# Causal masking of the attention probabilities moved to the Pool engine, with a four-slot exponential ring and the residual loaded straight into the accumulator

A Trainium2 kernel in raw Bass, reviewed for correctness before it was run.

## The reference

~~~python
import numpy as np
import jax
import jax.numpy as jnp
def _softmax(x, axis=-1):
    return jax.nn.softmax(x, axis=axis)
def _gelu(x):
    return jax.nn.gelu(x, approximate=True)
def _silu(x):
    return jax.nn.silu(x)
def _sigmoid(x):
    return jax.nn.sigmoid(x)
def _layernorm(x, axis=-1, eps=1e-05):
    m = jnp.mean(x, axis=axis, keepdims=True)
    v = jnp.var(x, axis=axis, keepdims=True)
    return (x - m) / jnp.sqrt(v + eps)
def _scatter_add(tgt, idx, src, axis=0):
    return tgt.at[idx].add(src)
def _segment_sum(src, seg, n):
    return jax.ops.segment_sum(src, seg, n)
kernel_name = 'mk_seq_preln_d1_jaxref_r4_3fe075'
def setup_inputs(seed: int=0):
    np.random.seed(seed)
    _w = jnp.asarray
    def _L0_attn_setup():
        import math
        import jax, jax.numpy as jnp
        import numpy as np
        HIDDEN = 256
        NUM_HEADS = 16
        NUM_QUERIES = 2
        NUM_Q_HEADS = NUM_HEADS * NUM_QUERIES
        HEAD_DIM = 64
        Q_DIM = NUM_Q_HEADS * HEAD_DIM
        KV_DIM = NUM_HEADS * HEAD_DIM
        BATCH, SEQ = (4, 256)
        def _alibi_slopes(num_heads: int) -> np.ndarray:
            closest_pow2 = 2 ** int(math.floor(math.log2(num_heads)))
            base = 2.0 ** (-2.0 ** (-(math.log2(closest_pow2) - 3)))
            powers = np.arange(1, closest_pow2 + 1, dtype=np.float32)
            slopes = base ** powers
            if closest_pow2 != num_heads:
                extra_base = 2.0 ** (-2.0 ** (-(math.log2(2 * closest_pow2) - 3)))
                extra_powers = np.arange(1, 2 * (num_heads - closest_pow2) + 1, 2, dtype=np.float32)
                slopes = np.concatenate([slopes, extra_base ** extra_powers])
            return slopes[:num_heads].astype(np.float32)
        ALIBI_SLOPES = jnp.asarray(_alibi_slopes(NUM_Q_HEADS))
        key = jax.random.key(seed)
        k1, k2, k3 = jax.random.split(key, 3)
        inputs = jax.random.normal(k1, (BATCH, SEQ, HIDDEN), dtype=jnp.float32)
        W_qkv = jax.random.normal(k2, (HIDDEN, Q_DIM + 2 * KV_DIM), dtype=jnp.float32) * (1.0 / math.sqrt(HIDDEN))
        W_out = jax.random.normal(k3, (Q_DIM, HIDDEN), dtype=jnp.float32) * (1.0 / math.sqrt(Q_DIM))
        return {'inputs': inputs, 'W_qkv': W_qkv, 'W_out': W_out}
    _L0_attn_in = _L0_attn_setup()
    def _L0_ffn_setup():
        import jax, jax.numpy as jnp
        import numpy as np
        D_MODEL, D_FF, RANK = (256, 1024, 64)
        B, S = (4, 1024)
        key = jax.random.key(seed)
        ks = jax.random.split(key, 7)
        return {'x': jax.random.normal(ks[0], (B, S, D_MODEL), dtype=jnp.float32), 'U1': jax.random.normal(ks[1], (D_MODEL, RANK), dtype=jnp.float32) * 0.02, 'V1': jax.random.normal(ks[2], (RANK, D_FF), dtype=jnp.float32) * 0.02, 'b1': jnp.zeros((D_FF,), dtype=jnp.float32), 'U2': jax.random.normal(ks[3], (D_FF, RANK), dtype=jnp.float32) * 0.02, 'V2': jax.random.normal(ks[4], (RANK, D_MODEL), dtype=jnp.float32) * 0.02, 'b2': jnp.zeros((D_MODEL,), dtype=jnp.float32)}
    _L0_ffn_in = _L0_ffn_setup()
    _d = {'L0_attn_inputs': _L0_attn_in['inputs'], 'L0_attn_W_qkv': _L0_attn_in['W_qkv'], 'L0_attn_W_out': _L0_attn_in['W_out'], 'L0_ffn_U1': _L0_ffn_in['U1'], 'L0_ffn_V1': _L0_ffn_in['V1'], 'L0_ffn_b1': _L0_ffn_in['b1'], 'L0_ffn_U2': _L0_ffn_in['U2'], 'L0_ffn_V2': _L0_ffn_in['V2'], 'L0_ffn_b2': _L0_ffn_in['b2']}
    _x0 = _d['L0_attn_inputs']
    _d['L0_attn_inputs'] = jax.random.normal(jax.random.fold_in(jax.random.key(seed), 1), (16, 512, 256), dtype=_x0.dtype)
    del _x0
    return _d
def reference(L0_attn_inputs, L0_attn_W_qkv, L0_attn_W_out, L0_ffn_U1, L0_ffn_V1, L0_ffn_b1, L0_ffn_U2, L0_ffn_V2, L0_ffn_b2):
    def _L0_attn_ref(inputs, W_qkv, W_out):
        import math
        import jax, jax.numpy as jnp
        import numpy as np
        HIDDEN = 256
        NUM_HEADS = 16
        NUM_QUERIES = 2
        NUM_Q_HEADS = NUM_HEADS * NUM_QUERIES
        HEAD_DIM = 64
        Q_DIM = NUM_Q_HEADS * HEAD_DIM
        KV_DIM = NUM_HEADS * HEAD_DIM
        BATCH, SEQ = (4, 256)
        def _alibi_slopes(num_heads: int) -> np.ndarray:
            closest_pow2 = 2 ** int(math.floor(math.log2(num_heads)))
            base = 2.0 ** (-2.0 ** (-(math.log2(closest_pow2) - 3)))
            powers = np.arange(1, closest_pow2 + 1, dtype=np.float32)
            slopes = base ** powers
            if closest_pow2 != num_heads:
                extra_base = 2.0 ** (-2.0 ** (-(math.log2(2 * closest_pow2) - 3)))
                extra_powers = np.arange(1, 2 * (num_heads - closest_pow2) + 1, 2, dtype=np.float32)
                slopes = np.concatenate([slopes, extra_base ** extra_powers])
            return slopes[:num_heads].astype(np.float32)
        ALIBI_SLOPES = jnp.asarray(_alibi_slopes(NUM_Q_HEADS))
        B, S, _ = inputs.shape
        qkv = inputs @ W_qkv
        q = qkv[..., :Q_DIM].reshape(B, S, NUM_Q_HEADS, HEAD_DIM).transpose(0, 2, 1, 3)
        k = qkv[..., Q_DIM:Q_DIM + KV_DIM].reshape(B, S, NUM_HEADS, HEAD_DIM).transpose(0, 2, 1, 3)
        v = qkv[..., Q_DIM + KV_DIM:].reshape(B, S, NUM_HEADS, HEAD_DIM).transpose(0, 2, 1, 3)
        k = jnp.repeat(k, NUM_QUERIES, axis=1)
        v = jnp.repeat(v, NUM_QUERIES, axis=1)
        pos = jnp.arange(S)
        rel = (pos[None, :] - pos[:, None]).astype(jnp.float32)
        bias = ALIBI_SLOPES[:, None, None] * rel[None, :, :]
        scores = jnp.einsum('bhqd,bhkd->bhqk', q, k) / math.sqrt(HEAD_DIM)
        scores = scores + bias[None]
        causal = pos[:, None] >= pos[None, :]
        scores = jnp.where(causal[None, None], scores, -jnp.inf)
        attn = jax.nn.softmax(scores, axis=-1)
        out = jnp.einsum('bhqk,bhkd->bhqd', attn, v)
        out = out.transpose(0, 2, 1, 3).reshape(B, S, Q_DIM)
        return out @ W_out
    def _L0_ffn_ref(x, U1, V1, b1, U2, V2, b2):
        import jax, jax.numpy as jnp
        import numpy as np
        D_MODEL, D_FF, RANK = (256, 1024, 64)
        B, S = (4, 1024)
        P = jnp.einsum('bsd,dr->bsr', x, U1)
        H = jax.nn.gelu(jnp.einsum('bsr,rf->bsf', P, V1) + b1)
        Q = jnp.einsum('bsf,fr->bsr', H, U2)
        return jnp.einsum('bsr,rd->bsd', Q, V2) + b2
    x = L0_attn_inputs
    x = x + _L0_attn_ref(_layernorm(x, axis=-1), L0_attn_W_qkv, L0_attn_W_out)
    x = x + _L0_ffn_ref(_layernorm(x, axis=-1), L0_ffn_U1, L0_ffn_V1, L0_ffn_b1, L0_ffn_U2, L0_ffn_V2, L0_ffn_b2)
    return x
_drawn_inputs = setup_inputs
def setup_inputs(seed=0):
    import zlib
    import numpy as np
    out = dict(_drawn_inputs(seed))
    spreads = {'L0_ffn_b1': (0.0, 0.8), 'L0_ffn_b2': (0.0, 0.8)}
    factors = {'L0_ffn_U1': 8.0, 'L0_ffn_V1': 8.0, 'L0_ffn_U2': 8.0, 'L0_ffn_V2': 8.0}
    for name, (base, spread) in spreads.items():
        noise = np.random.default_rng([zlib.crc32(name.encode()), seed]).standard_normal(out[name].shape)
        drawn = base * np.exp(spread * noise) if base else spread * noise
        out[name] = jnp.asarray(drawn.astype(out[name].dtype))
    for name, factor in factors.items():
        out[name] = (out[name] * factor).astype(out[name].dtype)
    return out
~~~

## The kernel before

This version passed the check below.

Parts that the change does not touch are left out, as marked.

~~~python
from contextlib import ExitStack
import concourse.bass as bass
from concourse import mybir
F32 = mybir.dt.float32
F16 = mybir.dt.float16
BF16 = mybir.dt.bfloat16
ALU = mybir.AluOpType
ACT = mybir.ActivationFunctionType
P = 128
D = 256
DC = D // P
S = 512
T = S // P
HD = 64
KV = 16
QD = 2 * KV * HD
KD = KV * HD
FF = 1024
FC = FF // P
RANK = 64
RING = 8
SEG = 5
AUG = 10
AUG0, MAX0 = 64, 96
ATT = 7
EPS = 1e-5
W_SCALE, WO_SCALE, FFN_SCALE = 16.0, 32.0, 8.0
Q_OUT = 1.0 / (W_SCALE * 8.0)
KV_OUT = 1.0 / W_SCALE
SCORE_BLOCKS = [[(0, 0, 0, 512)], [(1, 0, 0, 512)],
                [(0, 1, 0, 384), (0, 3, 384, 128)], [(1, 1, 0, 384), (1, 3, 384, 128)],
                [(0, 2, 0, 256), (1, 2, 256, 256)]]
P_AT = {(h, kt): (n, off) for n, blocks in enumerate(SCORE_BLOCKS) for h, kt, off, _ in blocks}
MAX_BLOCKS = [[(0, 3, 0)], [(0, 2, 0), (0, 0, 384)], [(0, 1, 0), (1, 1, 256)],
              [(1, 3, 0)], [(1, 2, 0), (1, 0, 384)]]
QK_DMAS = 6
MAX_SEG, K_SEG, V_SEG = 1, 0, 4
OUT_RING, OUT_GROUP, OUT_LAG, OUT_SEG = 8, 4, 12, 3
RSTD2_AT = {(8 + t, 4): t for t in range(T)}
LN2_AT = {(9 + t, 1): t for t in range(T)}
LN2_T_AT = {(9 + t, 2): t for t in range(T)}
U1_AT = {(9 + t, 4): t for t in range(T)}
FFN_PAIRS = {(13, 1): 0, (13, 3): 1, (14, 0): 2, (14, 2): 3}
U2_PAIRS = {(13, 4): 0, (14, 0): 1, (14, 2): 2, (14, 4): 3}
U2_START = 13 * SEG + 4
QF_AT, Y_AT = (15, 1), (15, 4)
X_PAIRS = {(15, 3): 0, (15, 4): 1}
# ... lines 48 to 84 left out
PROJ = {use: k % 2 for k, use in enumerate(projection_order())}
MULTIPLES = (1, 2, 4, 8, 16, 32, 64, 80, 192)
FREE = 1
FIRST, MID, LAST = "first", "mid", "last"
class Count:
# ... lines 90 to 99 left out
    def __gt__(self, n):
        return bool(self.regs) or self.value() > n
    def value(self):
        return self.i * self.times + self.plus
def out_use(s):
    return (s - OUT_LAG) % KV // OUT_GROUP, (s - OUT_LAG) % KV % OUT_GROUP
def a_slot(s):
    return (s - ATT - 2) % KV
def out_before(i, s):
    kv = s - ATT - 2
    return 16 * i + (kv - OUT_RING) // OUT_GROUP * OUT_GROUP + OUT_GROUP
def out_in(mode, s):
    return mode != LAST if s >= OUT_LAG else mode != FIRST
def in_stage(mode, s, lag):
    return s >= lag if mode == FIRST else s < lag if mode == LAST else True
def layer(nc, x, w_qkv, w_out, u1, v1, b1, u2, v2, b2, k_aug, q_aug, ident_d, ident_b_d, causal_d, out):
    B = x.shape[0]
    ctx = ExitStack()
    with ctx:
        def sb(name, shape, dt):
            return ctx.enter_context(nc.sbuf_tensor(name, shape, dt))
        def psum(name):
            return ctx.enter_context(nc.psum_tensor(name, [P, 512], F32))
        def sem(name):
            return ctx.enter_context(nc.semaphore(name))
# ... lines 125 to 127 left out
        v1s = [sb(f"v1_{p}", [P, FF], F16) for p in ("hi", "lo")]
        v2s = [sb(f"v2_{p}", [P, D], F16) for p in ("hi", "lo")]
        u2s = sb("u2_hi_lo", [P, FC, 2 * RANK], F16)
        b1c = sb("b1_cols", [P, FC], F32)
        b2b = sb("b2_rows", [P, D], F32)
        ident = sb("ident", [P, P], F32)
        ident_b = sb("ident_bf16", [P, P], BF16)
        causal = sb("causal", [P, S], BF16)
        nhalf = sb("nhalf", [P, T], F32)
        qa = sb("q_hi_lo", [P, RING, 2, S], F16)
        qb = sb("q_hi_aug", [P, RING, 2, S], F16)
        qs = [sb(f"q_pair_{p}", [P, 2, S], F16) for p in ("hi", "lo")]
        ks = [sb(f"k_pair_{p}", [P, S], F16) for p in ("hi", "lo")]
        ka = sb("k_lo_hi", [P, RING, S], F16)
        kb = sb("k_hi_aug", [P, RING, S], F16)
        v_hi = sb("v_hi_one", [P, T, KV, HD + 1], F16)
        v_lo = sb("v_lo", [P, T, KV, HD], F16)
        p_f = sb("p_f32", [P, 3, 512], F32)
        p_hi = sb("p_hi", [P, 2, SEG, 512], F16)
        p_lo = sb("p_lo", [P, 2, SEG, 512], F16)
        o_f = sb("o_f32", [P, T, 2 * HD], F32)
        rden = sb("rden", [P, 2, T], F32)
        ot = [sb(f"o_t_{p}", [P, OUT_RING, S], F16) for p in ("hi", "lo")]
        mcol = sb("row_max", [P, 2, T, 8], F32)
        mt = [sb(f"neg_max_t_{p}", [8, S], F16) for p in ("hi", "lo")]
        xt = sb("x_rows", [P, T, D], F32)
        xnt = [sb(f"xn_t_{p}", [P, DC, S], F16) for p in ("hi", "lo")]
        bst = sb("bn_stats", [P, T, 6], F32)
        agg = sb("bn_aggr", [P, T, 2], F32)
        veps = sb("var_eps", [P, T], F32)
        rstd = sb("rstd", [P, T], F32)
        xres = sb("x_residual", [P, T, D], F32)
        xacc = sb("x_acc", [P, T, D], F32)
        x2 = sb("x2_rows", [P, T, D], F32)
        bst2 = sb("bn_stats2", [P, T, 6], F32)
        agg2 = sb("bn_aggr2", [P, T, 2], F32)
        veps2 = sb("var_eps2", [P, T], F32)
        rstd2 = sb("rstd2", [P, T], F32)
# ... lines 166 to 171 left out
        qf_hi, qf_lo = h_hi[:, 0, :], h_lo[:, 0, :]
        score_bank = [psum("scores0"), psum("scores1")]
        max_bank = psum("max_scores")
        o_bank = psum("o_acc")
        proj_bank = [psum("proj0"), psum("proj1")]
        t_bank = psum("transposes")
        ffn_bank = psum("ffn_acc")
        w_in = [sem(f"w_in{n}") for n in range(4)]
        ident_in, const_in, split_hi, split_done, set_done = sem("ident_in"), sem("const_in"), sem("split_hi"), sem("split_done"), sem("set_done")
        zeroed, qaug_in, x_in, k_rows = sem("zeroed"), sem("qaug_in"), sem("x_in"), sem("k_rows_set")
        xres_in, y_out = sem("xres_in"), sem("y_out")
        qdup_in = [sem(f"qdup_in{r}") for r in range(RING)]
        kdup_in = [sem(f"kdup_in{r}") for r in range(RING // 2)]
        kaug_in = [sem(f"kaug_in{r}") for r in range(RING // 2)]
        m_in = [sem("m_in0"), sem("m_in1")]
        pe_scores, pe_max, pe_av, pe_ot, pe_m = sem("pe_scores"), sem("pe_max"), sem("pe_av"), sem("pe_ot"), sem("pe_m")
        pe_ln1, pe_ln2, pe_q, pe_k, pe_v = sem("pe_ln1"), sem("pe_ln2"), sem("pe_q"), sem("pe_k"), sem("pe_v")
        pe_op, pe_pp, pe_h, pe_u2, pe_y = sem("pe_op"), sem("pe_pp"), sem("pe_h"), sem("pe_u2"), sem("pe_y")
        hi_q, hi_k, hi_v, hi_ot, hi_m = sem("hi_q"), sem("hi_k"), sem("hi_v"), sem("hi_ot"), sem("hi_m")
        hi_ln1, hi_ln2, hi_pp, hi_qf = sem("hi_ln1"), sem("hi_ln2"), sem("hi_pp"), sem("hi_qf")
        exp_done, hi_p, lo_p = sem("exp_done"), sem("hi_p"), sem("lo_p")
        gelu_done, hi_h, lo_h = sem("gelu_done"), sem("hi_h"), sem("lo_h")
        max_done, lo_q, lo_k, lo_v, lo_ot, lo_m = sem("max_done"), sem("lo_q"), sem("lo_k"), sem("lo_v"), sem("lo_ot"), sem("lo_m")
        lo_ln1, lo_ln2, lo_pp, lo_qf = sem("lo_ln1"), sem("lo_ln2"), sem("lo_pp"), sem("lo_qf")
        recip_done, o_done, y_done, b2_done = sem("recip_done"), sem("o_done"), sem("y_done"), sem("b2_done")
        st1, ag1, ve1, rs1, xn_done = sem("ln1_stats"), sem("ln1_aggr"), sem("ln1_veps"), sem("ln1_rstd"), sem("ln1_done")
        acc_done, st2, ag2, ve2, rs2, x2n_done = sem("acc_done"), sem("ln2_stats"), sem("ln2_aggr"), sem("ln2_veps"), sem("ln2_rstd"), sem("ln2_done")
        gate = sem("gate")
        block = ctx.enter_context(nc.Block())
        def at(count):
            if not isinstance(count, Count):
                return count
            if not count.regs:
# ... lines 205 to 213 left out
        def iterations(name, eng, body):
# ... lines 215 to 221 left out
            body(Count(B), LAST)
        def x_src(b):
            return x[b].rearrange("(t p) d -> p t d", p=P)
        @block.sync
        def _(sp):
            sp.sem_inc(y_out, FREE)
            stage = [qa, qb]
            sp.dma_start(xt[:, :, :], x_src(0)).then_inc(x_in, 16)
            sp.dma_start(ident[:, :], ident_d).then_inc(ident_in, 16)
            for c in range(DC):
                sp.dma_start(stage[c][:, :, :, :].rearrange("p a b c -> p (a b c)").bitcast(F32),
                             w_qkv[c * P:(c + 1) * P, :]).then_inc(w_in[c], 16)
            for half in range(2):
                sp.dma_start(ot[half][:, :, :].rearrange("p a b -> p (a b)").bitcast(F32).rearrange("p (c n) -> p c n", n=D),
                             w_out[half * KV // 2 * P:(half + 1) * KV // 2 * P, :].rearrange("(c p) n -> p c n", p=P)).then_inc(w_in[2], 16)
            small = p_hi[:, :, :, :].rearrange("p a b c -> p (a b c)").bitcast(F32)
            for r in range(2):
                rows = slice(r * RANK, (r + 1) * RANK)
                sp.dma_start(small[rows, 0:FF], v1).then_inc(w_in[3], 16)
                sp.dma_start(small[rows, 1536:1536 + D], v2).then_inc(w_in[3], 16)
            sp.dma_start(small[:, 1024:1536].rearrange("p (c r) -> p c r", r=RANK),
                         u2.rearrange("(c p) r -> p c r", p=P)).then_inc(w_in[3], 16)
            sp.dma_start(small[:, 1792:1792 + DC * RANK].rearrange("p (c r) -> p c r", r=RANK),
                         u1.rearrange("(c p) r -> p c r", p=P)).then_inc(w_in[3], 16)
            sp.dma_start(causal[:, :], causal_d).then_inc(const_in, 16)
            sp.dma_start(ident_b[:, :], ident_b_d).then_inc(const_in, 16)
            sp.dma_start(b1c[:, :], b1).then_inc(const_in, 16)
            sp.dma_start(b2b[:, :], b2.rearrange("(o d) -> o d", o=1).to_broadcast([P, D])).then_inc(const_in, 16)
            sp.wait_ge(zeroed, 1)
            sp.wait_ge(k_rows, 2)
            sp.dma_start(qb[AUG0:AUG0 + AUG, :, :, :].rearrange("p a b c -> p (a b c)"), q_aug).then_inc(qaug_in, 16)
            def body(i, mode):
                for s in range(KV):
                    g = i * KV + s
                    if s % 4 == 2 and in_stage(mode, s, 6):
                        gr = i * 4 + (s - 6) // 4
                        sp.wait_ge(lo_m, at(gr + 1))
# ... lines 259 to 262 left out
                    if mode != LAST:
                        if s % 2 == 1:
# ... lines 265 to 267 left out
                            sp.dma_start(kb[AUG0:AUG0 + AUG, r0:r0 + 2, :],
                                         k_aug[:, s - 1:s + 1, :]).then_inc(kaug_in[r0 // 2], 16)
                            sp.wait_ge(hi_k, at(i * (KV // 2) + (s + 1) // 2))
                            for j in range(2):
# ... lines 272 to 283 left out
                            mine = qs[0][h * HD:(h + 1) * HD, s % 2, :]
                            sp.dma_start(qb[0:HD, r, h, :], mine).then_inc(qdup_in[r], 16)
                            sp.dma_start(qa[0:HD, r, h, :], mine).then_inc(qdup_in[r], 16)
                        sp.wait_ge(lo_q, at(g + 1))
                        for h in range(2):
                            sp.dma_start(qa[HD:P, r, h, :], qs[1][h * HD:(h + 1) * HD, s % 2, :]).then_inc(qdup_in[r], 16)
                    if s == 2 and mode != LAST:
                        if 16 * i - OUT_LAG > 0:
                            sp.wait_ge(acc_done, at(16 * i - OUT_LAG))
                        sp.dma_start(xres[:, :, :], x_src(i.value())).then_inc(xres_in, 16)
                    if s == 4 and mode != LAST:
                        sp.wait_ge(pe_ln1, at(2 * (i + 1)))
                        sp.dma_start(xt[:, :, :], x_src((i + 1).value() % B)).then_inc(x_in, 16)
                if mode != FIRST:
                    sp.wait_ge(y_done, at(2 * i + FREE))
                    sp.dma_start(out[(i - 1).value()].rearrange("(t p) d -> p t d", p=P), x2[:, :, :]).then_inc(y_out, 16)
            iterations("sp", sp, body)
            sp.wait_ge(y_out, 16 * B + FREE)
            sp.wait_ge(x_in, 16 * (B + 1))
        @block.tensor
        def _(pe):
# ... lines 305 to 307 left out
            pe.sem_inc(pe_y, FREE)
            def mm(out_ap, lhs, rhs, start, stop):
                return nc.tensor.matmul(out_ap, lhs, rhs, start=start, stop=stop, skip_group_check=True)
            def split_mm(out_ap, lhs, rhs, first=True, last=True):
# ... lines 312 to 327 left out
            def body(i, mode):
                proj_free = [(acc_done, 16 * i - OUT_LAG), (acc_done, 16 * i - OUT_LAG)]
                t_free = [(lo_ln1, 2 * (i + 1))]
                def next_proj(use, semaphore, count):
                    b = PROJ[use]
                    read, times = proj_free[b]
                    if times > 0:
                        pe.wait_ge(read, at(times))
                    proj_free[b] = (semaphore, count)
                    return proj_bank[b]
                def transposes_bank(semaphore, count):
                    read, times = t_free[0]
                    if times > 0:
                        pe.wait_ge(read, at(times))
                    t_free[0] = (semaphore, count)
                    return t_bank
                def scores(s, n):
                    a = i * KV + s - ATT
                    r = (s - ATT) % RING
                    if n == 0:
                        if (s - ATT) % 4 == 0:
                            q4 = (s - ATT) // 4
                            pe.wait_ge(m_in[q4 % 2], at(32 * (2 * i + q4 // 2 + 1)))
                    if SEG * a + n - 1 > 0:
                        pe.wait_ge(exp_done, at(SEG * a + n - 1))
                    bank = score_bank[(SEG * s + n) % 2]
                    for h, kt, off, width in SCORE_BLOCKS[n]:
                        keys = slice(kt * P, (kt + 1) * P)
                        o = bank[:, off:off + width]
                        mm(o, ka[:, r, keys], qa[:, r, h, kt * P:S], True, False)
                        mm(o[:, 0:P], causal[:, S - P:S], ident_b[:, :], False, False)
                        last = mm(o, kb[:, r, keys], qb[:, r, h, kt * P:S], False, True)
                    last.then_inc(pe_scores, 1)
                def max_scores(s, n):
                    g = i * KV + s - 2
                    r = (s - 2) % RING
                    if n == 0:
# ... lines 365 to 373 left out
                    if SEG * g + n + 1 - back > 0:
                        pe.wait_ge(max_done, at(SEG * g + n + 1 - back))
                    for h, qt, off in MAX_BLOCKS[n]:
                        width = (qt + 1) * P
# ... lines 378 to 387 left out
                def attend(s, h):
                    a = i * KV + s - ATT - 1
                    kv, slot = (s - ATT - 1) % KV, (s - 1) % 2
                    if h == 0:
                        pe.wait_ge(lo_p, at(SEG * (a + 1)))
                        if kv % 8 == 0:
                            pe.wait_ge(lo_v, at(i * 8 + (4 if kv == 0 else 0)))
                    if 2 * a + h > 0:
                        pe.wait_ge(o_done, at(2 * a + h))
# ... lines 397 to 426 left out
                def project_out(s):
                    group, t = out_use(s)
                    bank = next_proj(("out", s), acc_done, 16 * i + s - OUT_LAG + 1)
                    if t == 0:
                        pe.wait_ge(lo_ot, at(16 * i + s - OUT_LAG + OUT_GROUP))
                    for k in range(OUT_GROUP):
                        kv = OUT_GROUP * group + k
# ... lines 434 to 451 left out
                def ffn_h(pair):
                    for c in (2 * pair, 2 * pair + 1):
# ... lines 454 to 456 left out
                        mm(bank[:, :], v1s[1][:, c * P:(c + 1) * P], pp[:, :], True, False)
                        mm(bank[:, :], v1s[0][:, c * P:(c + 1) * P], pp[:, :], False, True).then_inc(pe_h, 1)
                def ffn_u2(pair):
                    for c in (2 * pair, 2 * pair + 1):
# ... lines 461 to 464 left out
                        pe.wait_ge(lo_h, at((i - 1) * FC + c + 1 + FREE))
                        mm(ffn_bank[:, :], u2s[:, c, :], h_lo[:, c % 2, :], False, c == FC - 1).then_inc(pe_u2, 1)
                def ffn_y(pair):
                    bank = next_proj(("y", pair), y_done, 2 * (i - 1) + pair + 1 + FREE)
# ... lines 469 to 474 left out
                    last.then_inc(pe_y, 1)
                for s in range(KV):
                    if mode == FIRST and s == 2:
                        pe.wait_ge(k_rows, 2)
                        pe.wait_ge(qaug_in, 16)
                    if mode == FIRST and s == 6:
                        pe.wait_ge(const_in, 64)
                    if mode == FIRST and s == 8:
                        pe.wait_ge(set_done, 1)
                    for n in range(SEG):
                        if in_stage(mode, s, ATT):
                            scores(s, n)
                        if n == MAX_SEG and s % 4 == 2 and in_stage(mode, s, 6):
                            transpose_max(s)
                        if in_stage(mode, s, 2):
                            max_scores(s, n)
                        if n == out_segment(s) and in_stage(mode, s, ATT + 2):
                            transpose_o(s)
                        if (s, n) in X_PAIRS and mode != LAST:
# ... lines 494 to 523 left out
        def _(act):
            def copy(out_ap, in_ap, scale=1.0):
                return nc.scalar.activation(out_ap, in_ap, ACT.Copy, scale=scale)
            for c, stage in enumerate((qa, qb)):
                act.wait_ge(w_in[c], 16)
                src = stage[:, :, :, :].rearrange("p a b c -> p (a b c)").bitcast(F32)
                copy(wqkv[0][:, c, :], src, W_SCALE).then_inc(split_hi, 1)
            def high_x(b, pair):
                act.wait_ge(pe_ln1, at(2 * b + pair + 1))
# ... lines 533 to 537 left out
            for half in range(2):
                last = copy(wo[0][:, half * KV // 2:(half + 1) * KV // 2, :],
                            ot[half][:, :, :].rearrange("p a b -> p (a b)").bitcast(F32).rearrange("p (c n) -> p c n", n=D), WO_SCALE)
            last.then_inc(split_hi, 1)
            act.wait_ge(w_in[3], 96)
            small = p_hi[:, :, :, :].rearrange("p a b c -> p (a b c)").bitcast(F32)
            copy(v1s[0][:, :], small[:, 0:FF], FFN_SCALE)
            copy(u2s[:, :, 0:RANK], small[:, 1024:1536].rearrange("p (c r) -> p c r", r=RANK), FFN_SCALE)
            copy(v2s[0][:, :], small[:, 1536:1536 + D], FFN_SCALE)
            copy(u1s[0][:, :, :], small[:, 1792:1792 + DC * RANK].rearrange("p (c r) -> p c r", r=RANK),
                 FFN_SCALE).then_inc(split_hi, 1)
            act.wait_ge(const_in, 64)
            def body(i, mode):
                def proj(*use):
                    return proj_bank[PROJ[use]]
                def exponentiate(s, n):
                    count = SEG * (i * KV + s - ATT) + n
                    act.wait_ge(pe_scores, at(count + 1))
                    back = 2 if s == 0 and n < 2 else 3
                    if count - back + 1 > 0:
                        act.wait_ge(lo_p, at(count - back + 1))
                    k = SEG * s + n
                    nc.scalar.activation(p_f[:, k % 3, :], score_bank[k % 2][:, :], ACT.Exp).then_inc(exp_done, 1)
                def high_p(s, n):
                    a = i * KV + s - ATT
                    act.wait_ge(exp_done, at(SEG * a + n + 1))
                    if n == 0:
                        if 2 * (a - 1) > 0:
                            act.wait_ge(pe_av, at(2 * (a - 1)))
                    k = (SEG * s + n) % (SEG * KV)
                    copy(p_hi[:, s % 2, n, :], p_f[:, k % 3, :]).then_inc(hi_p, 1)
                def high_k(s):
                    act.wait_ge(pe_k, at(i * (KV // 2) + (s + 1) // 2))
                    landed = QK_DMAS * 16 * (2 * i + (s - 3) // RING + 1)
                    if landed > 0:
                        act.wait_ge(kdup_in[(s - 3) % RING // 2], at(landed))
                    copy(ks[0][:, :], proj("k", s)[:, :], KV_OUT).then_inc(hi_k, 1)
                def high_q(s):
                    g = i * KV + s
                    act.wait_ge(pe_q, at(g + 1))
                    landed = QK_DMAS * 16 * (2 * i + (s - 2) // RING + 1)
                    if landed > 0:
                        act.wait_ge(qdup_in[(s - 2) % RING], at(landed))
                    copy(qs[0][:, s % 2, :], proj("q", s)[:, :], Q_OUT).then_inc(hi_q, 1)
                for s in range(KV):
                    g = i * KV + s
                    if mode == FIRST and s == ATT:
                        act.wait_ge(set_done, 1)
                    for n in range(SEG):
                        if n == q_segment(s) + 1 and mode != LAST:
                            high_q(s)
                        if n > 0 and in_stage(mode, s, ATT):
                            high_p(s, n - 1)
                        if n == 0 and in_stage(mode, s, ATT + 1):
                            if s > 0:
                                high_p(s - 1, SEG - 1)
                            else:
                                a = i * KV - ATT - 1
                                act.wait_ge(exp_done, at(SEG * (a + 1)))
                                copy(p_hi[:, 1, SEG - 1, :], p_f[:, (SEG * KV - 1) % 3, :]).then_inc(hi_p, 1)
                        if in_stage(mode, s, ATT):
                            exponentiate(s, n)
                        if n == MAX_SEG and s % 4 == 2 and in_stage(mode, s, 6):
                            gr = i * 4 + (s - 6) // 4
                            act.wait_ge(pe_m, at(gr + 1))
                            q4 = (s - 6) // 4 - 1
                            if 32 * (2 * i + q4 // 2 + 1) > 0:
                                act.wait_ge(m_in[q4 % 2], at(32 * (2 * i + q4 // 2 + 1)))
                            copy(mt[0][:, :], proj("max", s)[0:8, :], -1.0).then_inc(hi_m, 1)
                        if n == out_segment(s) and in_stage(mode, s, ATT + 2):
                            a = g - ATT - 2
                            act.wait_ge(pe_ot, at(a + 1))
                            if a_slot(s) % OUT_GROUP == 0:
                                if out_before(i, s) > 0:
                                    act.wait_ge(pe_op, at(out_before(i, s)))
                            copy(ot[0][:, a_slot(s) % OUT_RING, :], t_bank[:, :]).then_inc(hi_ot, 1)
                        if (s, n) in X_PAIRS and mode != LAST:
                            if X_PAIRS[s, n] == 0:
# ... lines 616 to 619 left out
                        if mode != FIRST:
                            if (s, n) in LN2_T_AT:
                                u = (i - 1) * 4 + LN2_T_AT[s, n]
                                act.wait_ge(pe_ln2, at(u + 1 + FREE))
                                act.wait_ge(pe_pp, at(u + FREE))
                                copy(x2nt[0][:, :, :], t_bank[:, 0:D].rearrange("p (c q) -> p c q", c=DC)).then_inc(hi_ln2, 1)
                            if (s, n) in FFN_PAIRS:
                                for c in (2 * FFN_PAIRS[s, n], 2 * FFN_PAIRS[s, n] + 1):
# ... lines 628 to 631 left out
                            if (s, n) == QF_AT:
                                act.wait_ge(pe_u2, at(i * FC))
                                copy(qf_hi, ffn_bank[:, :], 1.0 / FFN_SCALE).then_inc(hi_qf, 1)
                        if n == V_SEG and s % 8 < 4 and mode != LAST:
                            t, half = s % 8, s // 8
                            act.wait_ge(pe_v, at(i * 8 + half * 4 + t + 1))
                            if 2 * (i * KV + (0 if half else -8)) > 0:
                                act.wait_ge(pe_av, at(2 * (i * KV + (0 if half else -8))))
                            copy(v_hi[:, t, half * 8:(half + 1) * 8, 0:HD],
                                 proj("v", s)[:, :].rearrange("p (k d) -> p k d", d=HD), KV_OUT).then_inc(hi_v, 1)
                        if (s, n) in U1_AT and mode != FIRST:
                            t = U1_AT[s, n]
                            act.wait_ge(pe_pp, at((i - 1) * 4 + t + 1 + FREE))
                            if t == 0:
                                act.wait_ge(pe_h, at((i - 1) * FC + FREE))
                            copy(pp[0:RANK, t * P:(t + 1) * P], proj("p", t)[0:RANK, 0:P], 1.0 / FFN_SCALE).then_inc(hi_pp, 1)
            iterations("act", act, body)
        @block.vector
        def _(dve):
# ... lines 651 to 698 left out
                dve.wait_ge(hi_ln1, at(2 * b + pair + 1))
                cols = slice(pair * 256, (pair + 1) * 256)
                low(xnt[1][:, :, cols], t_bank[:, :].rearrange("p (c q) -> p c q", c=DC),
                    xnt[0][:, :, cols], 1.0).then_inc(lo_ln1, 1)
            low_x(0, 0)
            low_x(0, 1)
            dve.wait_ge(const_in, 64)
            def body(i, mode):
                def proj(*use):
                    return proj_bank[PROJ[use]]
                def maxima(s, n):
                    g = i * KV + s - 2
                    if n == 0 and (s - 2) % 4 == 0:
# ... lines 712 to 721 left out
                    last.then_inc(max_done, 1)
                def add_out(to, s, of):
                    t = out_use(s)[1]
                    nc.vector.scalar_tensor_tensor(out=to[:, t, :], in0=proj("out", s)[:, 0:D], scalar=1.0 / WO_SCALE,
                                                   in1=of[:, t, :], op0=ALU.mult, op1=ALU.add).then_inc(acc_done, 1)
                def normalise(s, h):
                    a = i * KV + s - ATT - 1
# ... lines 729 to 738 left out
                for s in range(KV):
                    g = i * KV + s
                    for n in range(SEG):
# ... lines 742 to 762 left out
                        if n == out_segment(s) + out_lag(s) and in_stage(mode, s, ATT + 2):
                            dve.wait_ge(hi_ot, at(g - ATT - 1))
                            low(ot[1][:, a_slot(s) % OUT_RING, :], t_bank[:, :], ot[0][:, a_slot(s) % OUT_RING, :],
                                1.0).then_inc(lo_ot, 1)
                        if (s, n) in X_PAIRS and mode != LAST:
                            low_x(i + 1, X_PAIRS[s, n])
                        if n == K_SEG + k_lag(s) and s % 2 == 1 and mode != LAST:
                            dve.wait_ge(hi_k, at(i * (KV // 2) + (s + 1) // 2))
                            low(ks[1][:, :], proj("k", s)[:, :], ks[0][:, :], KV_OUT).then_inc(lo_k, 1)
                        if n == q_segment(s) + q_lag(s) and mode != LAST:
                            dve.wait_ge(hi_q, at(g + 1))
                            low(qs[1][:, s % 2, :], proj("q", s)[:, :], qs[0][:, s % 2, :], Q_OUT).then_inc(lo_q, 1)
                        if n == OUT_SEG and out_in(mode, s):
                            group, t = out_use(s)
                            dve.wait_ge(pe_op, at(16 * i + s - OUT_LAG + 1))
                            if group == 0:
                                if t == 0:
                                    dve.wait_ge(xres_in, at(16 * (i + 1)))
                                add_out(xacc, s, xres)
                            elif group < KV // OUT_GROUP - 1:
                                add_out(xacc, s, xacc)
                            else:
                                if t == 0:
                                    dve.wait_ge(y_out, at(16 * (i - 1) + FREE))
                                add_out(x2, s, xacc)
                        if mode != FIRST:
                            if n == OUT_SEG and s in range(OUT_LAG - T, OUT_LAG):
                                t = out_use(s)[1]
                                u = (i - 1) * 4 + t
                                dve.wait_ge(acc_done, at(16 * i + s - OUT_LAG + 1))
                                nc.vector.bn_stats(bst2[:, t, :], x2[:, t, :]).then_inc(st2, 1)
                                dve.wait_ge(st2, at(u + 1))
# ... lines 795 to 837 left out
        def _(pool):
            pool.sem_inc(lo_h, FREE)
            pool.wait_ge(split_done, 1)
            def power1(b):
                pool.wait_ge(ve1, at(b + 1))
                nc.gpsimd.tensor_tensor(rstd[:, :], veps[:, :], nhalf[:, :], ALU.pow).then_inc(rs1, 1)
            power1(0)
            pool.wait_ge(rs1, 1)
            nc.gpsimd.memset(kb[HD:P, :, :].bitcast(F32), 0.0).then_inc(k_rows, 1)
            pool.wait_ge(k_rows, 1)
            nc.gpsimd.memset(kb[MAX0:MAX0 + 2, :, :], 1.0).then_inc(k_rows, 1)
            pool.wait_ge(k_rows, 2)
            pool.wait_ge(split_done, 3)
            nc.gpsimd.memset(qb[HD:P, :, :, :].bitcast(F32), 0.0).then_inc(zeroed, 1)
            pool.wait_ge(zeroed, 1)
            def body(i, mode):
                def low_p(count, slot, n, k):
                    pool.wait_ge(hi_p, at(count + 1))
                    nc.gpsimd.tensor_tensor(p_lo[:, slot, n, :], p_f[:, k % 3, :], p_hi[:, slot, n, :],
                                            ALU.subtract).then_inc(lo_p, 1)
                for s in range(KV):
                    for n in range(SEG):
                        if n > 0 and in_stage(mode, s, ATT):
                            low_p(SEG * (i * KV + s - ATT) + n - 1, s % 2, n - 1, SEG * s + n - 1)
                        if n == 0 and in_stage(mode, s, ATT + 1):
                            low_p(SEG * (i * KV + s - ATT) - 1, (s - 1) % 2, SEG - 1, (SEG * s - 1) % (SEG * KV))
                        if mode != FIRST:
                            if (s, n) in RSTD2_AT:
                                t = RSTD2_AT[s, n]
                                pool.wait_ge(ve2, at((i - 1) * 4 + t + 1))
                                nc.gpsimd.tensor_tensor(rstd2[:, t:t + 1], veps2[:, t:t + 1], nhalf[:, 0:1],
                                                        ALU.pow).then_inc(rs2, 1)
                            if before(s, n, 1) in LN2_AT:
                                t = LN2_AT[before(s, n, 1)]
                                pool.wait_ge(x2n_done, at((i - 1) * 4 + t + 1))
                                nc.gpsimd.tensor_tensor(x2[:, t, :], x2[:, t, :], b2b[:, :], ALU.add).then_inc(b2_done, 1)
                            if (s, n) in FFN_PAIRS:
                                pair = FFN_PAIRS[s, n]
                                for c in (2 * pair, 2 * pair + 1):
                                    pool.wait_ge(hi_h, at((i - 1) * FC + c + 1))
                                    nc.gpsimd.tensor_tensor(h_lo[:, c % 2, :], h_f[:, c % 2, :], h_hi[:, c % 2, :],
                                                            ALU.subtract).then_inc(lo_h, 1)
                    if s == 7 and mode != LAST:
                        power1(i + 1)
            pool.wait_ge(const_in, 64)
            iterations("pool", pool, body)
_NAMES = ["L0_attn_inputs", "L0_attn_W_qkv", "L0_attn_W_out", "L0_ffn_U1", "L0_ffn_V1", "L0_ffn_b1",
          "L0_ffn_U2", "L0_ffn_V2", "L0_ffn_b2"]
def constants():
    import numpy as np
    slope = (np.float64(2.0) ** -0.25) ** np.arange(1, 2 * KV + 1)
    slope = slope.astype(np.float32).astype(np.float64)
    s1 = slope.astype(np.float16).astype(np.float64)
    s2 = (slope - s1).astype(np.float16).astype(np.float64)
    pos = np.arange(S, dtype=np.float64)
    sk = (s1 + s2)[:, None] * pos[None, :]
# ... lines 894 to 910 left out
def kernel(**inputs):
    import ml_dtypes
    import numpy as _np
    import concourse.bacc as _bacc
    from concourse import mybir as _mybir
    from concourse.bass_utils import run_bass_kernel_spmd as _run
    nc = _bacc.Bacc("TRN2", target_bir_lowering=False, num_devices=1)
    arrays, args = {}, []
    k_aug, q_aug, ident, causal = constants()
    consts = {"k_aug": k_aug, "q_aug": q_aug, "ident": ident, "ident_b": ident.astype(ml_dtypes.bfloat16), "causal": causal.astype(ml_dtypes.bfloat16)}
    for name, a in [(n, inputs[n]) for n in _NAMES] + list(consts.items()):
        if name == "L0_ffn_b1":
            a = _np.asarray(a).reshape(FC, P).T
        a = _np.ascontiguousarray(a)
        arrays[f"in_{name}"] = a
        args.append(nc.dram_tensor(f"in_{name}", a.shape, _mybir.dt.from_np(a.dtype), kind="ExternalInput").ap())
    out = nc.dram_tensor("out_0", inputs["L0_attn_inputs"].shape, F32, kind="ExternalOutput").ap()
    layer(nc, *args, out)
    r = _run(nc, [arrays], core_ids=[0])
    return r.results[0]["out_0"]
~~~

## The change

The change takes the causal-mask matmul out of the score accumulation on TensorE. Instead, `affine_select` on Pool zeroes the upper triangle of each diagonal block after the exponential. `p_f` grows to four slots so that ScalarE can issue the next exponential before it copies the previous masked block. The residual rows are now loaded per row tile directly into `xacc`, which removes `xres`, and `ident_b` goes away with the mask matmul.

~~~diff
--- before.py
+++ after.py
@@ -33,8 +33,9 @@
 P_AT = {(h, kt): (n, off) for n, blocks in enumerate(SCORE_BLOCKS) for h, kt, off, _ in blocks}
 MAX_BLOCKS = [[(0, 3, 0)], [(0, 2, 0), (0, 0, 384)], [(0, 1, 0), (1, 1, 256)],
               [(1, 3, 0)], [(1, 2, 0), (1, 0, 384)]]
 QK_DMAS = 6
+PF_RING = 4
 MAX_SEG, K_SEG, V_SEG = 1, 0, 4
 OUT_RING, OUT_GROUP, OUT_LAG, OUT_SEG = 8, 4, 12, 3
 RSTD2_AT = {(8 + t, 4): t for t in range(T)}
 LN2_AT = {(9 + t, 1): t for t in range(T)}
@@ -111,9 +112,9 @@
 def out_in(mode, s):
     return mode != LAST if s >= OUT_LAG else mode != FIRST
 def in_stage(mode, s, lag):
     return s >= lag if mode == FIRST else s < lag if mode == LAST else True
-def layer(nc, x, w_qkv, w_out, u1, v1, b1, u2, v2, b2, k_aug, q_aug, ident_d, ident_b_d, causal_d, out):
+def layer(nc, x, w_qkv, w_out, u1, v1, b1, u2, v2, b2, k_aug, q_aug, ident_d, causal_d, out):
     B = x.shape[0]
     ctx = ExitStack()
     with ctx:
         def sb(name, shape, dt):
@@ -130,9 +131,8 @@
         u2s = sb("u2_hi_lo", [P, FC, 2 * RANK], F16)
         b1c = sb("b1_cols", [P, FC], F32)
         b2b = sb("b2_rows", [P, D], F32)
         ident = sb("ident", [P, P], F32)
-        ident_b = sb("ident_bf16", [P, P], BF16)
         causal = sb("causal", [P, S], BF16)
         nhalf = sb("nhalf", [P, T], F32)
         qa = sb("q_hi_lo", [P, RING, 2, S], F16)
         qb = sb("q_hi_aug", [P, RING, 2, S], F16)
@@ -141,9 +141,9 @@
         ka = sb("k_lo_hi", [P, RING, S], F16)
         kb = sb("k_hi_aug", [P, RING, S], F16)
         v_hi = sb("v_hi_one", [P, T, KV, HD + 1], F16)
         v_lo = sb("v_lo", [P, T, KV, HD], F16)
-        p_f = sb("p_f32", [P, 3, 512], F32)
+        p_f = sb("p_f32", [P, PF_RING, 512], F32)
         p_hi = sb("p_hi", [P, 2, SEG, 512], F16)
         p_lo = sb("p_lo", [P, 2, SEG, 512], F16)
         o_f = sb("o_f32", [P, T, 2 * HD], F32)
         rden = sb("rden", [P, 2, T], F32)
@@ -155,9 +155,8 @@
         bst = sb("bn_stats", [P, T, 6], F32)
         agg = sb("bn_aggr", [P, T, 2], F32)
         veps = sb("var_eps", [P, T], F32)
         rstd = sb("rstd", [P, T], F32)
-        xres = sb("x_residual", [P, T, D], F32)
         xacc = sb("x_acc", [P, T, D], F32)
         x2 = sb("x2_rows", [P, T, D], F32)
         bst2 = sb("bn_stats2", [P, T, 6], F32)
         agg2 = sb("bn_aggr2", [P, T, 2], F32)
@@ -178,9 +177,9 @@
         ffn_bank = psum("ffn_acc")
         w_in = [sem(f"w_in{n}") for n in range(4)]
         ident_in, const_in, split_hi, split_done, set_done = sem("ident_in"), sem("const_in"), sem("split_hi"), sem("split_done"), sem("set_done")
         zeroed, qaug_in, x_in, k_rows = sem("zeroed"), sem("qaug_in"), sem("x_in"), sem("k_rows_set")
-        xres_in, y_out = sem("xres_in"), sem("y_out")
+        xres_in, y_out = [sem(f"xres_in{t}") for t in range(T)], sem("y_out")
         qdup_in = [sem(f"qdup_in{r}") for r in range(RING)]
         kdup_in = [sem(f"kdup_in{r}") for r in range(RING // 2)]
         kaug_in = [sem(f"kaug_in{r}") for r in range(RING // 2)]
         m_in = [sem("m_in0"), sem("m_in1")]
@@ -188,9 +187,9 @@
         pe_ln1, pe_ln2, pe_q, pe_k, pe_v = sem("pe_ln1"), sem("pe_ln2"), sem("pe_q"), sem("pe_k"), sem("pe_v")
         pe_op, pe_pp, pe_h, pe_u2, pe_y = sem("pe_op"), sem("pe_pp"), sem("pe_h"), sem("pe_u2"), sem("pe_y")
         hi_q, hi_k, hi_v, hi_ot, hi_m = sem("hi_q"), sem("hi_k"), sem("hi_v"), sem("hi_ot"), sem("hi_m")
         hi_ln1, hi_ln2, hi_pp, hi_qf = sem("hi_ln1"), sem("hi_ln2"), sem("hi_pp"), sem("hi_qf")
-        exp_done, hi_p, lo_p = sem("exp_done"), sem("hi_p"), sem("lo_p")
+        exp_done, masked, hi_p, lo_p = sem("exp_done"), sem("masked"), sem("hi_p"), sem("lo_p")
         gelu_done, hi_h, lo_h = sem("gelu_done"), sem("hi_h"), sem("lo_h")
         max_done, lo_q, lo_k, lo_v, lo_ot, lo_m = sem("max_done"), sem("lo_q"), sem("lo_k"), sem("lo_v"), sem("lo_ot"), sem("lo_m")
         lo_ln1, lo_ln2, lo_pp, lo_qf = sem("lo_ln1"), sem("lo_ln2"), sem("lo_pp"), sem("lo_qf")
         recip_done, o_done, y_done, b2_done = sem("recip_done"), sem("o_done"), sem("y_done"), sem("b2_done")
@@ -243,9 +242,8 @@
                          u2.rearrange("(c p) r -> p c r", p=P)).then_inc(w_in[3], 16)
             sp.dma_start(small[:, 1792:1792 + DC * RANK].rearrange("p (c r) -> p c r", r=RANK),
                          u1.rearrange("(c p) r -> p c r", p=P)).then_inc(w_in[3], 16)
             sp.dma_start(causal[:, :], causal_d).then_inc(const_in, 16)
-            sp.dma_start(ident_b[:, :], ident_b_d).then_inc(const_in, 16)
             sp.dma_start(b1c[:, :], b1).then_inc(const_in, 16)
             sp.dma_start(b2b[:, :], b2.rearrange("(o d) -> o d", o=1).to_broadcast([P, D])).then_inc(const_in, 16)
             sp.wait_ge(zeroed, 1)
             sp.wait_ge(k_rows, 2)
@@ -286,12 +284,13 @@
                             sp.dma_start(qa[0:HD, r, h, :], mine).then_inc(qdup_in[r], 16)
                         sp.wait_ge(lo_q, at(g + 1))
                         for h in range(2):
                             sp.dma_start(qa[HD:P, r, h, :], qs[1][h * HD:(h + 1) * HD, s % 2, :]).then_inc(qdup_in[r], 16)
-                    if s == 2 and mode != LAST:
-                        if 16 * i - OUT_LAG > 0:
-                            sp.wait_ge(acc_done, at(16 * i - OUT_LAG))
-                        sp.dma_start(xres[:, :, :], x_src(i.value())).then_inc(xres_in, 16)
+                    if s in range(OUT_LAG - 2, OUT_LAG + 2) and mode != LAST:
+                        t = s - (OUT_LAG - 2)
+                        if 16 * i + t - 3 > 0:
+                            sp.wait_ge(acc_done, at(16 * i + t - 3))
+                        sp.dma_start(xacc[:, t, :], x_src(i.value())[:, t, :]).then_inc(xres_in[t], 16)
                     if s == 4 and mode != LAST:
                         sp.wait_ge(pe_ln1, at(2 * (i + 1)))
                         sp.dma_start(xt[:, :, :], x_src((i + 1).value() % B)).then_inc(x_in, 16)
                 if mode != FIRST:
@@ -354,9 +353,8 @@
                     for h, kt, off, width in SCORE_BLOCKS[n]:
                         keys = slice(kt * P, (kt + 1) * P)
                         o = bank[:, off:off + width]
                         mm(o, ka[:, r, keys], qa[:, r, h, kt * P:S], True, False)
-                        mm(o[:, 0:P], causal[:, S - P:S], ident_b[:, :], False, False)
                         last = mm(o, kb[:, r, keys], qb[:, r, h, kt * P:S], False, True)
                     last.then_inc(pe_scores, 1)
                 def max_scores(s, n):
                     g = i * KV + s - 2
@@ -477,9 +475,9 @@
                     if mode == FIRST and s == 2:
                         pe.wait_ge(k_rows, 2)
                         pe.wait_ge(qaug_in, 16)
                     if mode == FIRST and s == 6:
-                        pe.wait_ge(const_in, 64)
+                        pe.wait_ge(const_in, 48)
                     if mode == FIRST and s == 8:
                         pe.wait_ge(set_done, 1)
                     for n in range(SEG):
                         if in_stage(mode, s, ATT):
@@ -545,28 +543,27 @@
             copy(u2s[:, :, 0:RANK], small[:, 1024:1536].rearrange("p (c r) -> p c r", r=RANK), FFN_SCALE)
             copy(v2s[0][:, :], small[:, 1536:1536 + D], FFN_SCALE)
             copy(u1s[0][:, :, :], small[:, 1792:1792 + DC * RANK].rearrange("p (c r) -> p c r", r=RANK),
                  FFN_SCALE).then_inc(split_hi, 1)
-            act.wait_ge(const_in, 64)
+            act.wait_ge(const_in, 48)
             def body(i, mode):
                 def proj(*use):
                     return proj_bank[PROJ[use]]
                 def exponentiate(s, n):
                     count = SEG * (i * KV + s - ATT) + n
                     act.wait_ge(pe_scores, at(count + 1))
-                    back = 2 if s == 0 and n < 2 else 3
-                    if count - back + 1 > 0:
-                        act.wait_ge(lo_p, at(count - back + 1))
+                    if count - PF_RING + 1 > 0:
+                        act.wait_ge(lo_p, at(count - PF_RING + 1))
                     k = SEG * s + n
-                    nc.scalar.activation(p_f[:, k % 3, :], score_bank[k % 2][:, :], ACT.Exp).then_inc(exp_done, 1)
+                    nc.scalar.activation(p_f[:, k % PF_RING, :], score_bank[k % 2][:, :], ACT.Exp).then_inc(exp_done, 1)
                 def high_p(s, n):
                     a = i * KV + s - ATT
-                    act.wait_ge(exp_done, at(SEG * a + n + 1))
+                    act.wait_ge(masked, at(SEG * a + n + 1))
                     if n == 0:
                         if 2 * (a - 1) > 0:
                             act.wait_ge(pe_av, at(2 * (a - 1)))
                     k = (SEG * s + n) % (SEG * KV)
-                    copy(p_hi[:, s % 2, n, :], p_f[:, k % 3, :]).then_inc(hi_p, 1)
+                    copy(p_hi[:, s % 2, n, :], p_f[:, k % PF_RING, :]).then_inc(hi_p, 1)
                 def high_k(s):
                     act.wait_ge(pe_k, at(i * (KV // 2) + (s + 1) // 2))
                     landed = QK_DMAS * 16 * (2 * i + (s - 3) // RING + 1)
                     if landed > 0:
@@ -585,19 +582,19 @@
                         act.wait_ge(set_done, 1)
                     for n in range(SEG):
                         if n == q_segment(s) + 1 and mode != LAST:
                             high_q(s)
+                        if in_stage(mode, s, ATT):
+                            exponentiate(s, n)
                         if n > 0 and in_stage(mode, s, ATT):
                             high_p(s, n - 1)
                         if n == 0 and in_stage(mode, s, ATT + 1):
                             if s > 0:
                                 high_p(s - 1, SEG - 1)
                             else:
                                 a = i * KV - ATT - 1
-                                act.wait_ge(exp_done, at(SEG * (a + 1)))
-                                copy(p_hi[:, 1, SEG - 1, :], p_f[:, (SEG * KV - 1) % 3, :]).then_inc(hi_p, 1)
-                        if in_stage(mode, s, ATT):
-                            exponentiate(s, n)
+                                act.wait_ge(masked, at(SEG * (a + 1)))
+                                copy(p_hi[:, 1, SEG - 1, :], p_f[:, (SEG * KV - 1) % PF_RING, :]).then_inc(hi_p, 1)
                         if n == MAX_SEG and s % 4 == 2 and in_stage(mode, s, 6):
                             gr = i * 4 + (s - 6) // 4
                             act.wait_ge(pe_m, at(gr + 1))
                             q4 = (s - 6) // 4 - 1
@@ -701,9 +698,9 @@
                 low(xnt[1][:, :, cols], t_bank[:, :].rearrange("p (c q) -> p c q", c=DC),
                     xnt[0][:, :, cols], 1.0).then_inc(lo_ln1, 1)
             low_x(0, 0)
             low_x(0, 1)
-            dve.wait_ge(const_in, 64)
+            dve.wait_ge(const_in, 48)
             def body(i, mode):
                 def proj(*use):
                     return proj_bank[PROJ[use]]
                 def maxima(s, n):
@@ -775,11 +772,10 @@
                         if n == OUT_SEG and out_in(mode, s):
                             group, t = out_use(s)
                             dve.wait_ge(pe_op, at(16 * i + s - OUT_LAG + 1))
                             if group == 0:
-                                if t == 0:
-                                    dve.wait_ge(xres_in, at(16 * (i + 1)))
-                                add_out(xacc, s, xres)
+                                dve.wait_ge(xres_in[t], at(16 * (i + 1)))
+                                add_out(xacc, s, xacc)
                             elif group < KV // OUT_GROUP - 1:
                                 add_out(xacc, s, xacc)
                             else:
                                 if t == 0:
@@ -852,12 +848,21 @@
             pool.wait_ge(zeroed, 1)
             def body(i, mode):
                 def low_p(count, slot, n, k):
                     pool.wait_ge(hi_p, at(count + 1))
-                    nc.gpsimd.tensor_tensor(p_lo[:, slot, n, :], p_f[:, k % 3, :], p_hi[:, slot, n, :],
+                    nc.gpsimd.tensor_tensor(p_lo[:, slot, n, :], p_f[:, k % PF_RING, :], p_hi[:, slot, n, :],
                                             ALU.subtract).then_inc(lo_p, 1)
+                def mask_diagonal(s, n):
+                    pool.wait_ge(exp_done, at(SEG * (i * KV + s - ATT) + n + 1))
+                    blocks = [off for _, _, off, _ in SCORE_BLOCKS[n]]
+                    step = blocks[-1] - blocks[0] if len(blocks) > 1 else P
+                    p4 = p_f[:, (SEG * s + n) % PF_RING, :].rearrange("p (b c) -> p b c", c=P)[:, 0:blocks[-1] // P + 1:step // P, :]
+                    nc.gpsimd.affine_select(p4, p4, [[0, len(blocks)], [1, P]], ALU.is_ge, zero, base=0,
+                                            channel_multiplier=-1).then_inc(masked, 1)
                 for s in range(KV):
                     for n in range(SEG):
+                        if in_stage(mode, s, ATT):
+                            mask_diagonal(s, n)
                         if n > 0 and in_stage(mode, s, ATT):
                             low_p(SEG * (i * KV + s - ATT) + n - 1, s % 2, n - 1, SEG * s + n - 1)
                         if n == 0 and in_stage(mode, s, ATT + 1):
                             low_p(SEG * (i * KV + s - ATT) - 1, (s - 1) % 2, SEG - 1, (SEG * s - 1) % (SEG * KV))
@@ -878,9 +883,10 @@
                                     nc.gpsimd.tensor_tensor(h_lo[:, c % 2, :], h_f[:, c % 2, :], h_hi[:, c % 2, :],
                                                             ALU.subtract).then_inc(lo_h, 1)
                     if s == 7 and mode != LAST:
                         power1(i + 1)
-            pool.wait_ge(const_in, 64)
+            zero = pool.to_reg(0.0)
+            pool.wait_ge(const_in, 48)
             iterations("pool", pool, body)
 _NAMES = ["L0_attn_inputs", "L0_attn_W_qkv", "L0_attn_W_out", "L0_ffn_U1", "L0_ffn_V1", "L0_ffn_b1",
           "L0_ffn_U2", "L0_ffn_V2", "L0_ffn_b2"]
 def constants():
@@ -916,9 +922,9 @@
     from concourse.bass_utils import run_bass_kernel_spmd as _run
     nc = _bacc.Bacc("TRN2", target_bir_lowering=False, num_devices=1)
     arrays, args = {}, []
     k_aug, q_aug, ident, causal = constants()
-    consts = {"k_aug": k_aug, "q_aug": q_aug, "ident": ident, "ident_b": ident.astype(ml_dtypes.bfloat16), "causal": causal.astype(ml_dtypes.bfloat16)}
+    consts = {"k_aug": k_aug, "q_aug": q_aug, "ident": ident, "causal": causal.astype(ml_dtypes.bfloat16)}
     for name, a in [(n, inputs[n]) for n in _NAMES] + list(consts.items()):
         if name == "L0_ffn_b1":
             a = _np.asarray(a).reshape(FC, P).T
         a = _np.ascontiguousarray(a)
~~~

## The check

The check is the build for the chip, then a run in the instruction-level simulator with its race detector on. The run must end, and the outputs must be finite and agree with the reference within bounds. The ways it can end:

A. it passes
B. a data race: two accesses to the same memory (SBUF, PSUM or DRAM) that nothing orders, a PSUM bank conflict among them
C. a semaphore race: a wait that different increments can meet, or an increment or clear that is not ordered with a wait and can change what the wait sees
D. deadlock or hang: instructions wait on each other for ever, whether the build finds the cycle, the simulator stops, or the run times out
E. NaN or inf turns up in an output or on the way
F. wrong values: finite, but they differ from the reference by more than the check allows
G. a read of memory that was never written or still holds another tile's data, or an access out of bounds
H. the build refuses the kernel: no space, an operand or instruction that the hardware rules do not allow, or a check of the builder such as low-precision accumulation
I. the chip stops the program with an error

## The review, before the run

**Range of the exponential (least trusted).** Previously `mm(o[:, 0:P], causal[:, S - P:S], ident_b[:, :], ...)` pushed masked scores far negative before `ACT.Exp`. Now `nc.scalar.activation(p_f[:, k % PF_RING, :], score_bank[k % 2][:, :], ACT.Exp)` sees the raw upper triangle of every diagonal block.

The subtracted row maximum must be the causal one. A maximum over unmasked keys would have made the old probabilities underflow, and `causal` stays `[P, S]` wide for the maximum path. It therefore does not bound keys after the query.

ALiBi grows in that direction. The slopes are `2**(-0.25*j)`, so head 0 has 0.841.
- At key minus query = 127 the bias is +106.8. The scaled dot product is about unit variance and the row maximum is one or two, so the exponent is about 104.
- fp32 exp overflows above 88.7, so head 0 overflows from a distance of roughly 107 onward. That is some 200 elements in each of its four diagonal blocks, in every batch.
- Head 1 (0.707 × 127 = 89.8) can overflow in its corner.

ScalarE writes fp32 with no clamp, so `p_f` holds +inf. `mask_diagonal` replaces it with zero later, and a true select leaves the output finite. A simulator that demands finite values at each instruction stops at the exponential. A select done arithmetically would give inf·0 = NaN. The old order had no infinity anywhere.

**Mask geometry.** Scores put keys on partitions and queries on the free axis. `[[0, len(blocks)], [1, P]]` with `channel_multiplier=-1` keeps c − p ≥ 0, which is query ≥ key. The slices are `0:1:1`, `0:4:3` for offsets 0 and 384, and `0:3:2` for 0 and 256. All match `SCORE_BLOCKS`.

**p_f ring.** One batch has 80 segments and 80 % 4 = 0, so the slots continue across trips and the old special case can go. Exponential c waits for `lo_p` ≥ c − 3, so `low_p` of c − 4 has finished. The mask waits on `exp_done`, `high_p` on `masked`, and `low_p` on `hi_p`. Every pair is ordered, including the s == 0 wrap and the last trip.

**Deadlock.**
- ScalarE runs exp c, then high c − 1. Pool runs mask c, then low c − 1. From Pool, exp c waits only for low c − 4, whose inputs precede it.
- PE issues `scores(s, 0)` first in its segment. An `attend(s, 0)` waiting for the previous head's last `lo_p` is therefore not upstream of the exponential that Pool now needs first.
- No cycle found.

**PSUM.** PE still waits for `exp_done` of c − 2 before reusing a score bank. Dropping the middle matmul leaves one start and one stop per block.

**Residual into xacc.**
- Group 3 of the previous batch reads `xacc[:, t]` at s = 8 + t and brings `acc_done` to 16i + t − 3. The DMA at s = 10 + t waits for exactly that value.
- On the first trip the value is at most 0, so there is no wait and nothing to protect.
- DVE waits `xres_in[t]` ≥ 16(i + 1) at s = 12 + t. Each semaphore has one DMA in flight.
- SP's new waits follow that step's q, k and max DMAs, and they depend on DVE work two steps earlier. They are safe.

**Constants.** Three DMAs now raise `const_in`, and all four waits moved from 64 to 48. The argument order of `layer` matches `consts`. In the shown code, no use of `ident_b` or `xres` remains.

**Build.** The SBUF total falls: 4 KiB plus 256 B per partition leave and 2 KiB come in. There are four more semaphores. `zero` is assigned before `iterations` runs `body`. The strided in-place `affine_select` with a register fill is a small risk.

**Numerics after masking.** Masked entries become 0 in both `p_hi` and `p_lo`. Kept entries are at most about 1, so fp16 is safe.

Everything except the unbounded exponential closes.

Chances: A 0.27, B 0.03, C 0.01, D 0.03, E 0.58, F 0.03, G 0.01, H 0.04, I 0.00.

Forecast: E

## The result

The version produced NaN or inf.

~~~text
NonfiniteError: dt.float32@scores1_set:[[512, 128], [1, 512]]_acted has 237 nonfinite elements, 0.36163330078125%
~~~

## Why

**The fault.** The change deletes `mm(o[:, 0:P], causal[:, S - P:S], ident_b[:, :], False, False)` from `scores`. That matmul held the upper triangle of each diagonal block down before the exponential. Its replacement, `mask_diagonal`, waits on `exp_done` and edits `p_f`, so it runs after the exponential. `nc.scalar.activation(p_f[:, k % PF_RING, :], score_bank[k % 2][:, :], ACT.Exp)` therefore receives raw scores for keys that lie after the query.

The row maximum cannot bound those scores, since it must be a causal one. A maximum that included later keys would have driven the kept probabilities to underflow in the earlier version, which passed. The `max_scores` matmuls themselves are left out, so this is an inference.

**The arithmetic.** ALiBi grows with key minus query. Head 0 has slope 2^-0.25 = 0.841, so the corner of a diagonal block carries 0.841 × 127 = +106.8. fp32 exp overflows above about 88.7. With a scaled dot product of about unit variance and a row maximum of one or two, overflow begins near a distance of 107. A 128 × 128 block has 128 − d elements at distance d. Distances 107 to 127 give 21 × 22 / 2 = 231 elements, and the message reports 237.

**Why `scores1`.** The first exponential is at s = ATT = 7, n = 0, where k = 5 × 7 + 0 = 35. That is odd, so it reads `score_bank[1]`, created as `psum("scores1")`. `SCORE_BLOCKS[0]` is `[(0, 0, 0, 512)]`, one diagonal block of head 0. The reported pattern is 128 × 512 = 65,536 elements, and 237 / 65,536 is the printed percentage. A segment with two diagonal blocks of head 0, such as n = 2, should give about twice as many. The run stopped at the exponential's result, before Pool could overwrite anything.

**Repair.** None is shown. The smallest one, not run, puts the deleted matmul back together with what it needs: `ident_b` with its DMA, its entry in `consts` and its argument of `layer`, and the four `const_in` waits at 64. Masked scores then go far negative, the exponential gives about zero, and the `affine_select` becomes redundant. It should cure this failure, because the exponent is bounded again as in the version that passed.

By this estimate only heads 0 and 1 need it on these inputs. Head 1 reaches 0.707 × 127 = 89.8, while head 2 reaches 0.595 × 127 = 75.5, about 13 below the limit. Emitting the matmul only for the first KV head would keep most of the saving, also not run. The select itself cannot move ahead of the exponential while the scores are in PSUM, because Pool cannot access PSUM.

**Unrelated lines.** The four-slot `p_f` ring, the new order of `exponentiate` and `high_p`, the `xacc` loads with `xres_in[t]`, and the strides of the select play no part.

**Not settled.** The run ended here, so it says nothing of the values, ordering or `affine_select` behaviour after this point. The suffixes `_set` and `_acted` are read as the activation's result over that bank; nothing shown defines them.

## On a chip

The run shows only the checker's objection; harm on a chip is not settled. The Trainium skill's "ScalarE: Activation LUTs" says exp turns a +Inf input into +Inf and that out-of-range inputs are clamped to ±max, but not what a finite input near 105 gives. If the result is inf and Pool's select truly replaces it with zero, the output would be unaffected by it; an arithmetic select would leave NaN, and nothing shown says which it is.

## The review in hindsight

The forecast was right, and for the right cause. The deciding step was to ask what ScalarE sees once the mask comes after it: "Now `nc.scalar.activation(p_f[:, k % PF_RING, :], score_bank[k % 2][:, :], ACT.Exp)` sees the raw upper triangle of every diagonal block." It then put a number on that input, 0.841 × 127 = 106.8 against 88.7. It also argued that the row maximum must be causal, since otherwise the old probabilities would have underflowed.

Its estimate of "some 200 elements" in each of head 0's diagonal blocks fits the 237 reported. Giving A 0.27 allowed for the select erasing the infinity, but the listed outcome E already covers NaN or inf "on the way", so a lower figure for A was justified. One step was available and not taken: k = 35 at s = 7, n = 0 shows that the very first exponential is already affected, on `scores1`.

## What to carry to other kernels

When a mask moves from before an exponential to after it, compute the largest masked input the exponential can now see, using the largest slope or bias and the longest distance within a tile. A maximum taken over kept entries is not guaranteed to bound the masked ones. Overwriting an infinity later does not help under a check that inspects the activation's result, so look at intermediates as well as outputs.
